# Reordering the query transposes on the tensor engine, and their copy and store on the scalar engine, within the phase-one pipeline

A Trainium2 kernel in raw Bass, reviewed for correctness before it was run.

## The reference

~~~python
import numpy as np
import jax
import jax.numpy as jnp
def _softmax(x, axis=-1):
    return jax.nn.softmax(x, axis=axis)
def _gelu(x):
    return jax.nn.gelu(x, approximate=True)
def _silu(x):
    return jax.nn.silu(x)
def _sigmoid(x):
    return jax.nn.sigmoid(x)
def _layernorm(x, axis=-1, eps=1e-05):
    m = jnp.mean(x, axis=axis, keepdims=True)
    v = jnp.var(x, axis=axis, keepdims=True)
    return (x - m) / jnp.sqrt(v + eps)
def _scatter_add(tgt, idx, src, axis=0):
    return tgt.at[idx].add(src)
def _segment_sum(src, seg, n):
    return jax.ops.segment_sum(src, seg, n)
kernel_name = 'mk_cond_resid_d4_seqx_r4_c012d0'
def setup_inputs(seed: int=0):
    np.random.seed(seed)
    _w = jnp.asarray
    def _rec_inputs():
        import jax
        import jax.numpy as jnp
        _rk = jax.random.key(seed)
        x = -0.000125 + 0.9999 * jax.random.normal(jax.random.fold_in(_rk, 1), (64, 64, 512), jnp.float32)
        _lenS = 64 - jax.random.randint(jax.random.fold_in(_rk, 7), (64,), 0, max(1, 64 // 4) + 1, jnp.int32)
        _lenS2 = 64 - jax.random.randint(jax.random.fold_in(_rk, 8), (64,), 0, max(1, 64 // 4) + 1, jnp.int32)
        itok_B_0_15 = jax.random.randint(jax.random.fold_in(_rk, 11), (64,), 0, 16, jnp.int32)
        itok_B_0_6 = jax.random.randint(jax.random.fold_in(_rk, 12), (64,), 0, 7, jnp.int32)
        itok_Bx257_0_4111 = jax.random.randint(jax.random.fold_in(_rk, 13), (64, 257), 0, 1028, jnp.int32)
        itok_B_37_3939 = jax.random.randint(jax.random.fold_in(_rk, 14), (64,), 37, 985, jnp.int32)
        itok_B_0_7 = jax.random.randint(jax.random.fold_in(_rk, 15), (64,), 0, 8, jnp.int32)
        fside_8xS_0 = -0.00162727 + 0.0609077 * jax.random.normal(jax.random.fold_in(_rk, 16), (8, 64), jnp.float32)
        return (x, itok_B_0_15, itok_B_0_6, itok_Bx257_0_4111, itok_B_37_3939, itok_B_0_7, fside_8xS_0)
    x, itok_B_0_15, itok_B_0_6, itok_Bx257_0_4111, itok_B_37_3939, itok_B_0_7, fside_8xS_0 = _rec_inputs()
    def _L0_cond_setup():
        import jax, jax.numpy as jnp
        import numpy as np
        key = jax.random.key(seed)
        k1, k2, k3, k4 = jax.random.split(key, 4)
        B, S, IN, OUT, E = (64, 64, 512, 512, 16)
        bound = 1.0 / np.sqrt(IN)
        x = jax.random.normal(k1, (B, S, IN), dtype=jnp.float32)
        idx = jax.random.randint(k2, (B,), 0, E, dtype=jnp.int64)
        W = jax.random.uniform(k3, (E, IN, OUT), dtype=jnp.float32, minval=-bound, maxval=bound)
        b = jnp.full((E, OUT), 0.1, dtype=jnp.float32)
        return {'x': x, 'id': idx, 'W': W, 'b': b}
    _L0_cond_all = _L0_cond_setup()
    _L0_cond_in = {k: v for k, v in _L0_cond_all.items() if k in ('W', 'b')}
    del _L0_cond_all
    def _L1_cond_setup():
        import jax, jax.numpy as jnp
        import numpy as np
        B, T, D_IN, D_OUT = (16, 512, 512, 512)
        N_ADAPTERS, RANK = (8, 16)
        key = jax.random.key(seed)
        k_x, k_w, k_a, k_b, k_s, k_idx = jax.random.split(key, 6)
        x = jax.random.normal(k_x, (B, T, D_IN), dtype=jnp.float32)
        W = jax.random.normal(k_w, (D_OUT, D_IN), dtype=jnp.float32) * (1.0 / np.sqrt(D_IN))
        A = jax.random.normal(k_a, (N_ADAPTERS, RANK, D_IN), dtype=jnp.float32) * 0.02
        Bm = jax.random.normal(k_b, (N_ADAPTERS, D_OUT, RANK), dtype=jnp.float32) * 0.02
        scalings = jnp.ones((N_ADAPTERS,), dtype=jnp.float32)
        adapter_idx = jax.random.randint(k_idx, (B,), 0, N_ADAPTERS, dtype=jnp.int32)
        return {'x': x, 'W': W, 'A': A, 'Bm': Bm, 'scalings': scalings, 'adapter_idx': adapter_idx}
    _L1_cond_all = _L1_cond_setup()
    _L1_cond_in = {k: v for k, v in _L1_cond_all.items() if k in ('W', 'A', 'Bm', 'scalings')}
    del _L1_cond_all
    def _L2_cond_setup():
        import jax, jax.numpy as jnp
        import numpy as np
        H, G, HD = (8, 4, 64)
        GSZ = H // G
        BLOCK = 16
        WINDOW = 256
        SCALE = 256.0 ** (-0.5)
        EPS = 1e-06
        THETA = 10000.0
        B, T, D = (16, 4, 512)
        NBLK = 257
        def _rms(x, scale):
            var = jnp.mean(x * x, axis=-1, keepdims=True)
            return x * jax.lax.rsqrt(var + EPS) * (1.0 + scale)
        def _rope(x, pos):
            half = HD // 2
            inv = 1.0 / THETA ** (jnp.arange(half, dtype=jnp.float32) / half)
            ang = pos[:, :, None].astype(jnp.float32) * inv
            cos = jnp.cos(ang)[:, None, :, :]
            sin = jnp.sin(ang)[:, None, :, :]
            x1, x2 = (x[..., :half], x[..., half:])
            return jnp.concatenate([x1 * cos - x2 * sin, x2 * cos + x1 * sin], axis=-1)
        key = jax.random.key(seed)
        ks = jax.random.split(key, 10)
        inv_d = 1.0 / np.sqrt(D)
        return {'x': jax.random.normal(ks[0], (B, T, D), jnp.float32), 'Wq': jax.random.normal(ks[1], (H * HD, D), jnp.float32) * inv_d, 'Wk': jax.random.normal(ks[2], (G * HD, D), jnp.float32) * inv_d, 'Wv': jax.random.normal(ks[3], (G * HD, D), jnp.float32) * inv_d, 'Wo': jax.random.normal(ks[4], (D, H * HD), jnp.float32) * inv_d, 'q_norm_scale': jax.random.normal(ks[5], (HD,), jnp.float32) * 0.02, 'k_norm_scale': jax.random.normal(ks[6], (HD,), jnp.float32) * 0.02, 'k_blocks': jax.random.normal(ks[7], (B * NBLK, G, BLOCK, HD), jnp.float32), 'v_blocks': jax.random.normal(ks[8], (B * NBLK, G, BLOCK, HD), jnp.float32), 'block_tables': jnp.arange(B * NBLK, dtype=jnp.int32).reshape(B, NBLK), 'kv_lens': jax.random.randint(ks[9], (B,), 0, 1024, dtype=jnp.int32)}
    _L2_cond_all = _L2_cond_setup()
    _L2_cond_in = {k: v for k, v in _L2_cond_all.items() if k in ('Wq', 'Wk', 'Wv', 'Wo', 'q_norm_scale', 'k_norm_scale', 'k_blocks', 'v_blocks')}
    del _L2_cond_all
    def _L3_cond_setup():
        import jax, jax.numpy as jnp
        import numpy as np
        B, C, T = (64, 64, 512)
        D, N = (64, 8)
        key = jax.random.key(seed)
        k_x, k_s, k_w, k_b = jax.random.split(key, 4)
        scale = 1.0 / np.sqrt(C)
        x = jax.random.normal(k_x, (B, C, T), dtype=jnp.float32)
        subjects = jax.random.randint(k_s, (B,), 0, N, dtype=jnp.int64)
        weights = jax.random.normal(k_w, (N, C, D), dtype=jnp.float32) * scale
        bias = jax.random.normal(k_b, (N, D), dtype=jnp.float32) * scale
        return {'x': x, 'subjects': subjects, 'weights': weights, 'bias': bias}
    _L3_cond_all = _L3_cond_setup()
    _L3_cond_in = {k: v for k, v in _L3_cond_all.items() if k in ('weights',)}
    del _L3_cond_all
    return {'x': x, 'itok_B_0_15': itok_B_0_15, 'itok_B_0_6': itok_B_0_6, 'itok_Bx257_0_4111': itok_Bx257_0_4111, 'itok_B_37_3939': itok_B_37_3939, 'itok_B_0_7': itok_B_0_7, 'fside_8xS_0': fside_8xS_0, 'L0_cond_W': _L0_cond_in['W'], 'L0_cond_b': _L0_cond_in['b'], 'L1_cond_W': _L1_cond_in['W'], 'L1_cond_A': _L1_cond_in['A'], 'L1_cond_Bm': _L1_cond_in['Bm'], 'L1_cond_scalings': _L1_cond_in['scalings'], 'L2_cond_Wq': _L2_cond_in['Wq'], 'L2_cond_Wk': _L2_cond_in['Wk'], 'L2_cond_Wv': _L2_cond_in['Wv'], 'L2_cond_Wo': _L2_cond_in['Wo'], 'L2_cond_q_norm_scale': _L2_cond_in['q_norm_scale'], 'L2_cond_k_norm_scale': _L2_cond_in['k_norm_scale'], 'L2_cond_k_blocks': _L2_cond_in['k_blocks'], 'L2_cond_v_blocks': _L2_cond_in['v_blocks'], 'L3_cond_weights': _L3_cond_in['weights']}
def reference(x, itok_B_0_15, itok_B_0_6, itok_Bx257_0_4111, itok_B_37_3939, itok_B_0_7, fside_8xS_0, L0_cond_W, L0_cond_b, L1_cond_W, L1_cond_A, L1_cond_Bm, L1_cond_scalings, L2_cond_Wq, L2_cond_Wk, L2_cond_Wv, L2_cond_Wo, L2_cond_q_norm_scale, L2_cond_k_norm_scale, L2_cond_k_blocks, L2_cond_v_blocks, L3_cond_weights):
    import jax
    import jax.numpy as jnp
    def _L0_cond_ref(x, id, W, b):
        import jax, jax.numpy as jnp
        import numpy as np
        Wg = W[id]
        bg = b[id]
        out = jnp.einsum('bsi,bio->bso', x, Wg) + bg[:, None, :]
        return out
    def _L1_cond_ref(x, W, A, Bm, scalings, adapter_idx):
        import jax, jax.numpy as jnp
        import numpy as np
        B, T, D_IN, D_OUT = (16, 512, 512, 512)
        N_ADAPTERS, RANK = (8, 16)
        H = jnp.einsum('btd,od->bto', x, W)
        A_b = A[adapter_idx]
        B_b = Bm[adapter_idx]
        s_b = scalings[adapter_idx]
        xa = jnp.einsum('btd,brd->btr', x, A_b)
        delta = jnp.einsum('btr,bor->bto', xa, B_b)
        delta = jax.lax.stop_gradient(delta * s_b[:, None, None])
        return H + delta
    def _L2_cond_ref(x, Wq, Wk, Wv, Wo, q_norm_scale, k_norm_scale, k_blocks, v_blocks, block_tables, kv_lens):
        import jax, jax.numpy as jnp
        import numpy as np
        H, G, HD = (8, 4, 64)
        GSZ = H // G
        BLOCK = 16
        WINDOW = 256
        SCALE = 256.0 ** (-0.5)
        EPS = 1e-06
        THETA = 10000.0
        B, T, D = (16, 4, 512)
        NBLK = 257
        def _rms(x, scale):
            var = jnp.mean(x * x, axis=-1, keepdims=True)
            return x * jax.lax.rsqrt(var + EPS) * (1.0 + scale)
        def _rope(x, pos):
            half = HD // 2
            inv = 1.0 / THETA ** (jnp.arange(half, dtype=jnp.float32) / half)
            ang = pos[:, :, None].astype(jnp.float32) * inv
            cos = jnp.cos(ang)[:, None, :, :]
            sin = jnp.sin(ang)[:, None, :, :]
            x1, x2 = (x[..., :half], x[..., half:])
            return jnp.concatenate([x1 * cos - x2 * sin, x2 * cos + x1 * sin], axis=-1)
        Bx, Tx, _ = x.shape
        q = jnp.einsum('btd,od->bto', x, Wq).reshape(Bx, Tx, H, HD).transpose(0, 2, 1, 3)
        k = jnp.einsum('btd,od->bto', x, Wk).reshape(Bx, Tx, G, HD).transpose(0, 2, 1, 3)
        v = jnp.einsum('btd,od->bto', x, Wv).reshape(Bx, Tx, G, HD).transpose(0, 2, 1, 3)
        q = _rms(q, q_norm_scale)
        k = _rms(k, k_norm_scale)
        pos = kv_lens[:, None] + jnp.arange(Tx, dtype=jnp.int32)
        q = _rope(q, pos)
        k = _rope(k, pos)
        slot = pos // BLOCK
        off = pos % BLOCK
        blk = jnp.take_along_axis(block_tables, slot, axis=1)
        k_blocks = k_blocks.at[blk, :, off, :].set(k.transpose(0, 2, 1, 3))
        v_blocks = v_blocks.at[blk, :, off, :].set(v.transpose(0, 2, 1, 3))
        k_all = k_blocks[block_tables].transpose(0, 2, 1, 3, 4).reshape(Bx, G, -1, HD)
        v_all = v_blocks[block_tables].transpose(0, 2, 1, 3, 4).reshape(Bx, G, -1, HD)
        S = k_all.shape[2]
        qg = q.reshape(Bx, G, GSZ, Tx, HD)
        scores = jnp.einsum('bghtd,bgsd->bghts', qg, k_all) * SCALE
        kpos = jnp.arange(S, dtype=jnp.int32)
        allowed = (kpos[None, None, :] <= pos[:, :, None]) & (kpos[None, None, :] > pos[:, :, None] - WINDOW)
        scores = jnp.where(allowed[:, None, None, :, :], scores, -jnp.inf)
        p = jax.nn.softmax(scores, axis=-1)
        o = jnp.einsum('bghts,bgsd->bghtd', p, v_all).reshape(Bx, H, Tx, HD)
        o = o.transpose(0, 2, 1, 3).reshape(Bx, Tx, H * HD)
        return jnp.einsum('bto,do->btd', o, Wo)
    def _L3_cond_ref(x, subjects, weights, bias):
        import jax, jax.numpy as jnp
        import numpy as np
        B, C, T = (64, 64, 512)
        D, N = (64, 8)
        w = weights[subjects]
        b = bias[subjects]
        out = jnp.einsum('bct,bcd->bdt', x, w)
        out = out + b[:, :, None]
        return out
    x = x + _L0_cond_ref(x, itok_B_0_15, L0_cond_W, L0_cond_b)
    x = x + _L1_cond_ref(x, L1_cond_W, L1_cond_A, L1_cond_Bm, L1_cond_scalings, itok_B_0_6)
    x = x + _L2_cond_ref(x, L2_cond_Wq, L2_cond_Wk, L2_cond_Wv, L2_cond_Wo, L2_cond_q_norm_scale, L2_cond_k_norm_scale, L2_cond_k_blocks, L2_cond_v_blocks, itok_Bx257_0_4111, itok_B_37_3939)
    x = x + _L3_cond_ref(x, itok_B_0_7, L3_cond_weights, fside_8xS_0)
    return x
_drawn_inputs = setup_inputs
def setup_inputs(seed=0):
    import zlib
    import numpy as np
    out = dict(_drawn_inputs(seed))
    spreads = {'L0_cond_b': (0.10000000149011612, 0.6), 'L1_cond_scalings': (1.0, 0.6)}
    factors = {'L2_cond_q_norm_scale': 8.0,
     'L2_cond_k_norm_scale': 64.0,
     'L2_cond_k_blocks': 3.181,
     'L2_cond_Wk': 4.945}
    for name, (base, spread) in spreads.items():
        noise = np.random.default_rng([zlib.crc32(name.encode()), seed]).standard_normal(out[name].shape)
        drawn = base * np.exp(spread * noise) if base else spread * noise
        out[name] = jnp.asarray(drawn.astype(out[name].dtype))
    for name, factor in factors.items():
        out[name] = (out[name] * factor).astype(out[name].dtype)
    return out
~~~

## The kernel before

This version passed the check below.

Parts that the change does not touch are left out, as marked.

~~~python
import concourse.bass as bass
from concourse import mybir
from contextlib import ExitStack
F32 = mybir.dt.float32
F32R = mybir.dt.float32r
I32 = mybir.dt.int32
ALU = mybir.AluOpType
ACT = mybir.ActivationFunctionType
AX = mybir.AxisListType
NB, T, D = 64, 64, 512
P = 128
DC = D // P
NP = NB // 2
NE, NA, RANK, NS = 16, 8, 16, 8
H, G, HD = 8, 4, 64
GP = G // 2
BLK, NSLOT, NBLK = 16, 257, 4112
WIN = 256
NK = WIN + T
KVD = 2 * G * HD
WSLOT = (WIN + T) // BLK + 1
WHALF = (WSLOT + 1) // 2
NWIN = 254
RUNS = T // BLK + 1
NRUN = NB * RUNS
REAL_COLS = (0, 12, 12 + RUNS * BLK, 12 + RUNS * BLK + NRUN, 12 + NA + RUNS * BLK + NRUN)
REALS = REAL_COLS[4] + 2 * HD
PREP_STEP = NP - 22
MERGE_PARTS = 4
ROW_STEP = NP - 5
EPS = 1e-6
ROLES = 3
ROLE_ROWS = ROLES * RANK
NONE = 60000
BIG = float(2.0 ** 100)
NEGLEN = WIN + WSLOT * BLK
BITS = 9
PAIR = 2
ROWLEN = NK + 2 ** BITS
KV_SLOTS = 8
KV_AHEAD = 2
KV_EARLY = 4
PACE = 3
PV_INCS = 1
WARM, WARM_X, WARM_T, WARM_Q, WARM_KEYS = 9, 6, 6, 24, 26
OWN = P
BANK = 512
S0 = (0, 3 * BANK - NK, NK, 3 * BANK - 2 * NK)
PLACE = (0, 1, 3, 2)
# ... lines 50 to 53 left out
def build(nc, a):
    ctx = ExitStack()
    with ctx:
        def sb(name, shape, dt=F32, scope=ctx):
            return scope.enter_context(nc.sbuf_tensor(name, shape, dt))
        def sem(name):
            return ctx.enter_context(nc.semaphore(name))
        old_pairs = a["kvrows"].rearrange("(q r) n -> q (r n)", r=PAIR)
        new_rows = nc.dram_tensor("new_rows", (NB * T, KVD), F32).ap()
        x2_dram = nc.dram_tensor("x2_dram", (NP, P, D), F32).ap()
        q_dram = nc.dram_tensor("q_dram", (NB, P, GP * P), F32).ap()
        writer = nc.dram_tensor("writer", (NBLK, BLK), I32).ap()
        tok_dram = nc.dram_tensor("tok_dram", (NB, RUNS * BLK), F32).ap()
        blk_dram = nc.dram_tensor("blk_dram", (NB, RUNS), F32).ap()
# ... lines 68 to 153 left out
        banks = ctx.enter_context(nc.psum_tensor("banks", [P, 8 * BANK], F32))
# ... lines 155 to 202 left out
        SMALL_DMAS = 2
        IN_DMAS = 5
        TOK_PARTS = 4
        PAIR_DMAS = 5
# ... lines 207 to 214 left out
        COLUMN_PARTS, WHOLE = ((0, D // 2), (D // 2, D)), ((0, D),)
        def is_last(pair):
            return isinstance(pair, int) and pair == NP - 1
        def on(n, lag, count):
            return not isinstance(n, int) or 0 <= n - lag < count
        def wait(eng, semaphore, value):
            if not isinstance(value, int) or value > 0:
                eng.wait_ge(semaphore, value)
        waits_passed = {"pool": sem("pool_waits_passed"), "dve": sem("dve_waits_passed")}
        def wait_alone(eng, name, semaphore, value):
            wait(eng, semaphore, value)
            if not isinstance(value, int):
                eng.sem_inc(waits_passed[name], 1)
        block = ctx.enter_context(nc.Block())
        @block.sync
        def _(sp):
# ... lines 231 to 320 left out
            def load_queries(b, s):
                wait(sp, s_done, b * G - 3 * G if not isinstance(b, int) or b >= 4 else 0)
                if isinstance(b, int) and b == NB - 2:
                    sp.wait_ge(st_q[1], NP // 2 * 16)
# ... lines 325 to 353 left out
        def _(pool):
# ... lines 355 to 380 left out
            SIDE = {PREP_STEP + 3 * MERGE_PARTS: store_writers}
            for n in range(3):
                SIDE[PREP_STEP + 3 * MERGE_PARTS + 1 + n] = lambda n=n: load_writers(4 * n, 4 * n + 4)
            def phase_one(k, j, s):
# ... lines 385 to 398 left out
                if isinstance(k, int) and k == 2:
                    sum_x_bias(2, 1, 0)
                if on(k, -1, NP) and not (isinstance(k, int) and k == 1):
                    sum_x_bias(k + 1, j + s, 1 - s)
                if on(k, 0, NP):
# ... lines 404 to 470 left out
        def _(pe):
# ... lines 472 to 483 left out
                else:
                    pe.wait_ge(ld_w0[2 * s], 16 * (j + 1))
                    pe.wait_ge(ld_w0[2 * s + 1], 16 * (j + 1))
                wait(pe, x1_ready, k)
                for c in range(DC):
                    if isinstance(k, int) and k == 0 and c == DC // 2:
                        pe.wait_ge(ld_w0[0], 16)
                        pe.wait_ge(ld_w0[1], 16)
                    for h in range(2):
                        last = nc.tensor.matmul(ps_l0[T * h:T * h + T, :], xt[:, s, c, T * h:T * h + T],
                                                w0[:, 2 * s + h, c * D:(c + 1) * D], start=(c == 0), stop=(c == DC - 1))
                last.then_inc(l0_done, 1)
                if isinstance(k, int) and k == 0:
                    warm_up(WARM_X)
            def transpose_x2(k, r):
                pe.wait_ge(x2_ready, k)
                wait(pe, x2lo_ready, k - 1)
                for c in range(DC):
                    last = nc.tensor.transpose(ps_t2[:, c * P:(c + 1) * P], x2[:, r, c * P:(c + 1) * P], ident[:, :])
                last.then_inc(t2_done, 1)
            def adapt_down(k, s):
                pe.wait_ge(pa_ready, k + 1)
                pe.wait_ge(x1t_ready, k + 1)
                wait(pe, xa_ready, k)
                if isinstance(k, int) and k == NP - 1:
                    pe.wait_ge(idx_ready, 1)
                for c in range(DC):
                    for h in range(2):
                        last = nc.tensor.matmul(ps_la[T * h:T * h + T, 0:T], pair_a[:, s, h, c, :], x1t[:, c, T * h:T * h + T],
                                                start=(c == 0), stop=(c == DC - 1))
                last.then_inc(la_done, 1)
            def project_inputs(k, s):
                if isinstance(k, int) and k == NP:
                    pe.wait_ge(x2hi_ready, k)
                    pe.wait_ge(ab_ready, k - 1)
                    pe.wait_ge(sqv_ready, k - 1)
                    for ps_out, n0, done in ((ps_kv, D, kv_done), (ps_q, 0, qkv_done)):
                        for x_part, w_part in ((x2t_hi, wqkv_hi), (x2t_hi, wqkv_lo), (x2t_lo, wqkv_hi)):
                            if x_part is x2t_lo:
                                pe.wait_ge(x2lo_ready, k)
                            for c in range(DC):
                                last = nc.tensor.matmul(ps_out[:, :], x_part[:, c, :], w_part[:, c, n0:n0 + D],
                                                        start=(c == 0 and x_part is x2t_hi and w_part is wqkv_hi),
                                                        stop=(c == DC - 1 and x_part is x2t_lo))
                        last.then_inc(done, 1)
                elif on(k, 1, NP):
                    pe.wait_ge(x2hi_ready, k)
                    wait(pe, ab_ready, k - 1)
                    wait(pe, sqv_ready, k - 1)
                    if isinstance(k, int) and k == 1:
                        pe.wait_ge(w_hi_ready, 2)
                    for ps_out, n0 in ((ps_q, 0), (ps_kv, D)):
                        if isinstance(k, int) and k == 1 and n0 == D:
                            pe.wait_ge(w_hi_ready, 3)
                        for c in range(DC):
                            nc.tensor.matmul(ps_out[:, :], x2t_hi[:, c, :], wqkv_hi[:, c, n0:n0 + D], start=(c == 0), stop=False)
                    pe.wait_ge(x2lo_ready, k)
                    if isinstance(k, int) and k == 1:
                        pe.wait_ge(wqkv_lo_ready, 1)
                    for ps_out, n0 in ((ps_q, 0), (ps_kv, D)):
                        if n0 == D and on(k, 0, NP) and not (isinstance(k, int) and k == 1):
                            adapt_down(k, s)
                        if isinstance(k, int) and k == 1 and n0 == D:
                            pe.wait_ge(wqkv_lo_ready, 2)
                        for c in range(DC):
                            nc.tensor.matmul(ps_out[:, :], x2t_lo[:, c, :], wqkv_hi[:, c, n0:n0 + D], start=False, stop=False)
                        for c in range(DC):
                            last = nc.tensor.matmul(ps_out[:, :], x2t_hi[:, c, :], wqkv_lo[:, c, n0:n0 + D], start=False, stop=(c == DC - 1))
                    last.then_inc(qkv_done, 1)
            def transpose_queries(k, s):
                if isinstance(k, int) and k == NP + 1:
                    pe.wait_ge(q_last, 1)
                else:
                    pe.wait_ge(rot_ready, k - 1)
                wait(pe, qt_ready, k - 2)
                for c in range(DC):
                    last = nc.tensor.transpose(ps_t3[:, c * P:(c + 1) * P], q_rot[:, s, c * P:(c + 1) * P], ident[:, :])
                last.then_inc(t3_done, 1)
            def phase_one(k, j, s):
                r = 1 - s
                if isinstance(k, int) and k == 1:
                    transpose_x2(k, r)
                    project_inputs(k, s)
                    experts(k, j, s)
                else:
                    if on(k, 0, NP):
                        experts(k, j, s)
                    if on(k, 1, NP):
                        transpose_x2(k, r)
                if isinstance(k, int) and k == NP - 1:
                    pe.wait_ge(rows_ready, 1)
                    pe.wait_ge(xa_ready, NP - 1)
                    for c in range(2):
                        nc.tensor.transpose(ps_la[:, (1 + c) * P:(2 + c) * P], rows[0][:, c:WIN:PAIR], ident[:, :])
                    nc.tensor.transpose(ps_la[:, P + WIN:], rows[0][:, WIN:WIN + P], ident[:, :]).then_inc(idx_t, 1)
                if on(k, 2, NP) and not (isinstance(k, int) and k == NP):
                    transpose_queries(k, s)
                if on(k, 0, NP):
                    pe.wait_ge(x1_ready, k + 1)
                    wait(pe, x1hi_ready, k)
                    if isinstance(k, int) and k == 0:
                        pe.wait_ge(ld_ident, 16)
                    for c in range(DC):
                        last = nc.tensor.transpose(ps_t1[:, c * P:(c + 1) * P], x1[:, s, c * P:(c + 1) * P], ident[:, :])
                    last.then_inc(t1_done, 1)
                    if isinstance(k, int) and k == 0:
                        warm_up(WARM_T)
                if not (isinstance(k, int) and k == 1):
                    project_inputs(k, s)
                if isinstance(k, int) and k == NP:
                    transpose_queries(k, s)
                    pe.wait_ge(x1_ready, NP)
                    keep_warm(WARM_Q)
                if on(k, 0, NP):
                    if isinstance(k, int) and k < 2:
                        adapt_down(k, s)
                    wait(pe, x2_ready, k)
                    if isinstance(k, int) and k == 0:
                        pe.wait_ge(w_hi_ready, 1)
                        pe.wait_ge(w1_lo_ready, 1)
                    pe.wait_ge(x1hi_ready, k + 1)
                    pe.wait_ge(x1lo_ready, k + 1)
                    for x_part, w_part in ((x1t_hi, w1_hi), (x1t_hi, w1_lo), (x1t_lo, w1_hi)):
                        for c in range(DC):
                            nc.tensor.matmul(ps_l1[:, :], x_part[:, c, :], w_part[:, c, :],
                                             start=(c == 0 and x_part is x1t_hi and w_part is w1_hi), stop=False)
                    pe.wait_ge(xa_ready, k + 1)
                    pe.wait_ge(pb_ready, k + 1)
                    nc.tensor.matmul(ps_l1[:, :], xa_parts[:, :], pair_b_parts[:, :], start=False, stop=True).then_inc(h_done, 1)
            loop(pe, phase_one, 2, 4, NP + 2, NP - 2)
            pe.wait_ge(idx_ready, 1)
            pe.wait_ge(x2_ready, NP)
            pe.wait_ge(ab_ready, NP)
            pe.wait_ge(sqv_ready, NP)
            pe.wait_ge(qt_ready, NP)
            own_kt = ps_kt[:, 0:T + NK].rearrange("p (n t) -> p n t", t=T)[:, 0::5, :]
            def transpose_keys(b, j, s, p):
                if p == 0:
                    pe.wait_ge(g_old[s], 16 * (j + 1))
                    pe.wait_ge(g_new[s], 48 * (j + 1))
                wait(pe, kt_ready, 2 * b + p)
                for c in range(2):
                    nc.tensor.transpose(ps_kt[:, T + c * P:T + (c + 1) * P], kv[:, s, c, p * P:(p + 1) * P], ident[:, :])
                last = nc.tensor.transpose(own_kt, kv[:, s, 2, p * P:(p + 1) * P], ident[:, :])
                last.then_inc(kt_done, 1)
            keep_warm(WARM_KEYS)
            for p in range(GP):
                transpose_keys(0, 0, 0, p)
            def phase_two(b, j, s):
                r = (s - 1) % KV_SLOTS
                first_half, second_half = s % 2 == 1 and on(b, 3, NB), s % 2 == 0 and on(b, 4, NB)
                pair = (b // 2 if isinstance(b, int) else j * (KV_SLOTS // 2) + s // 2) - (1 if s % 2 else 2)
                pair_s = (s // 2 + s % 2) % 2
                def scores():
                    pe.wait_ge(ld_q[s % 4], 16 * (j * 2 + s // 4 + 1))
                    wait(pe, sm_ready, G * b)
                    pe.wait_ge(kt_ready, 2 * b + 2)
                    def piece(g, n0, n1):
                        r0, k0 = HD * (g % 2), T * (1 - PLACE[g] % 2)
                        return nc.tensor.matmul(banks[:, S0[g] + n0:S0[g] + n1], q_in[r0:r0 + HD, s % 4, g // 2, :],
                                                kt[r0:r0 + HD, s % 2, g // 2, k0 + n0:k0 + n1], start=True, stop=True)
                    piece(2, BANK - NK, NK).then_inc(s_shared, 1)
                    piece(1, 0, NK).then_inc(s_done, 1)
                    piece(0, 0, NK).then_inc(s_done, 1)
                    piece(3, P, NK)
                    piece(2, 0, BANK - NK).then_inc(s_done, 1)
                    pe.wait_ge(s_shared, b + 1)
                    piece(3, 0, P).then_inc(s_done, 1)
                def transpose_probs():
                    pe.wait_ge(prob_ready, G * b)
                    wait(pe, pt2_ready, b - 1)
                    for p in range(GP):
                        last = nc.tensor.transpose(ps_pt2[:, p * P:(p + 1) * P], prob[:, r % 2, (5 * p + 2) * P:(5 * p + 3) * P], ident[:, :])
                    last.then_inc(pt_done, 1)
                    wait(pe, ot_ready, b - 1)
                    for p, copied in ((0, pt0_ready), (1, pt1_ready)):
                        wait(pe, copied, b - 1)
                        for q in range(2):
                            for c in range(2):
                                last = nc.tensor.transpose(ps_pt[p][:, (q * 2 + c) * P:(q * 2 + c + 1) * P],
                                                           prob[:, r % 2, (5 * p + 3 * q + c) * P:(5 * p + 3 * q + c + 1) * P], ident[:, :])
                        last.then_inc(pt_done, 1)
                def values():
                    pe.wait_ge(pt0_ready, b)
                    pe.wait_ge(pt1_ready, b)
                    pe.wait_ge(pt2_ready, b)
                    for p in range(GP):
                        for c in range(2):
                            for q in range(2):
                                v0 = G * HD + (2 * p + q) * HD
                                nc.tensor.matmul(ps_o[p][HD * q:HD * q + HD, :], kv[:, r, c, v0:v0 + HD], pt[:, p, PLACE[2 * p + q] % 2, c, :],
                                                 start=(c == 0), stop=False, skip_group_check=True)
                    for q in range(2):
                        for p in range(GP):
                            v0, e = G * HD + (2 * p + q) * HD, PLACE[2 * p + q] % 2
                            last = nc.tensor.matmul(ps_o[p][HD * q:HD * q + HD, :], kv[T * e:T * e + T, r, 2, v0:v0 + HD],
                                                    pt2[T * e:T * e + T, p, :], start=False, stop=True, skip_group_check=True)
                    last.then_inc(pv_done, 1)
                def project(chunks, out, n0=0, n1=D):
                    for c in chunks:
                        for n, (o_part, w_part) in enumerate(((ot_hi, wo_hi), (ot_hi, wo_lo), (ot_lo, wo_hi))):
                            last = nc.tensor.matmul(out[:, n0:n1], o_part[:, pair_s, c, :], w_part[:, c, n0:n1],
                                                    start=(c == 0 and n == 0), stop=(c == DC - 1 and n == 2))
                    return last
                if on(b, 0, NB):
                    scores()
                if on(b, -1, NB):
                    transpose_keys(b + 1, j + (s == KV_SLOTS - 1), (s + 1) % KV_SLOTS, 0)
                behind_probs = isinstance(b, int) and b == NB
                if second_half and not behind_probs and not is_last(pair):
                    project(range(DC // 2, DC), ps_x).then_inc(wo_done, 1)
                if on(b, 1, NB):
                    transpose_probs()
                if second_half and behind_probs:
                    project(range(DC // 2, DC), ps_x).then_inc(wo_done, 1)
                if on(b, -1, NB):
                    transpose_keys(b + 1, j + (s == KV_SLOTS - 1), (s + 1) % KV_SLOTS, 1)
                if first_half:
                    pe.wait_ge(ot_ready, 2 * pair + 2)
                    if isinstance(b, int) and b == 3:
                        pe.wait_ge(wo_hi_ready, 1)
                        pe.wait_ge(wo_lo_ready, DC)
                    if is_last(pair):
                        for i, (n0, n1) in enumerate(COLUMN_PARTS):
                            project(range(DC), ps_last[i], n0, n1).then_inc(wo_done, 1)
                    else:
                        wait(pe, x4_ready, pair)
                        project(range(DC // 2), ps_x)
                if behind_probs:
                    values()
                if second_half:
                    pe.wait_ge(ld_pair[pair_s], PAIR_DMAS * 16 * (j * 2 + s // 4))
                    for i, (n0, n1) in enumerate(COLUMN_PARTS if is_last(pair) else WHOLE):
                        pe.wait_ge(x3_ready, pair + 1 + i)
                        nc.tensor.matmul((ps_mix[i] if is_last(pair) else ps_x)[:, n0:n1], bd[:, pair_s, :], x3[:, pair_s, n0:n1],
                                         start=True, stop=True).then_inc(l3_done, 1)
                if on(b, 1, NB) and not behind_probs:
                    values()
            loop(pe, phase_two, KV_SLOTS, KV_SLOTS, NB + 3, NB - KV_SLOTS)
        @block.scalar
        def _(act):
            act.dma_start(numbers[:, :], a["numbers"]).then_inc(ld_small, 16)
            act.dma_start(reals[:, :], a["reals"]).then_inc(ld_small, 16)
            act.wait_ge(ld_w1, 16)
            nc.scalar.activation(w1_hi[:, :, :], w1_stage, ACT.Copy).then_inc(w_hi_ready, 1)
            def take_adapters(k, s):
                for h in range(2):
                    n = act.value_load(ids_sb[0:1, 3, bass.ds(k * 2 + h, 1)], min_val=0, max_val=NA - 1)
                    act.dma_start(pair_b[T * h:T * h + ROLE_ROWS, s, :], a["lb"][bass.ds(n, 1)].rearrange("o q d -> (o q) d")).then_inc(
                        ld_pb[s], 16)
                    last = nc.scalar.activation(
                        pair_a[:, s, h, :, 0:ROLE_ROWS].rearrange("p c (q r) -> p c q r", r=RANK),
                        lora_a[:, :, bass.ds(n * RANK, RANK)].unsqueeze(2).to_broadcast([P, DC, ROLES, RANK]), ACT.Copy,
                        scale=scaling[:, bass.ds(n, 1)])
                last.then_inc(pa_ready, 1)
            def round_adapters(k, j, s):
                act.wait_ge(ld_pb[s], 2 * 16 * (j + 1))
                wait(act, pb_ready, k)
                nc.scalar.activation(pair_b_hi[:, :], pair_b[:, s, :], ACT.Copy).then_inc(pb_hi_ready, 1)
            act.wait_ge(ld_ids, 16)
            act.wait_ge(ld_small, 2 * 16)
            act.wait_ge(pb_set, 2)
            act.wait_ge(ld_la, 16)
            for k in range(2):
                take_adapters(k, k)
            round_adapters(0, 0, 0)
            def copy_queries(k, j, s):
                act.wait_ge(t3_done, k - 1)
                wait(act, st_q[s], 16 * j - 16)
                nc.scalar.activation(q_t[:, s, :, :, :], ps_t3[:, :].rearrange("p (c h t) -> p h c t", c=DC, h=2),
                                     ACT.Copy).then_inc(qt_ready, 1)
            def store_queries(k, s):
                act.wait_ge(qt_ready, k - 1)
                act.dma_start(q_dram[bass.ds(k * 2 - 4, 2)].rearrange("h p n -> p h n"),
                              q_t[:, s, :, :, :].rearrange("p h c t -> p h (c t)")).then_inc(st_q[s], 16)
            def phase_one(k, j, s):
                r = 1 - s
                if on(k, 1, NP):
                    act.wait_ge(t2_done, k)
                    wait(act, qkv_done, k - 1)
                    nc.scalar.activation(x2t_hi[:, :, :].rearrange("p c t -> p (c t)"), ps_t2[:, :], ACT.Copy).then_inc(x2hi_ready, 1)
                if on(k, 2, NP) and not (isinstance(k, int) and k == NP):
                    copy_queries(k, j, s)
                if on(k, 0, NP):
                    act.wait_ge(t1_done, k + 1)
                    wait(act, h_done, k)
                    nc.scalar.activation(x1t_hi[:, :, :].rearrange("p c t -> p (c t)"), ps_t1[:, :], ACT.Copy).then_inc(x1hi_ready, 1)
                    nc.scalar.activation(x1t[:, :, :].rearrange("p c t -> p (c t)"), ps_t1[:, :], ACT.Copy).then_inc(x1t_ready, 1)
                if on(k, 0, NP):
                    act.wait_ge(la_done, k + 1)
                    wait(act, xa_ready, k)
                    nc.scalar.activation(xa_hi[:, :], ps_la[:, 0:T], ACT.Copy).then_inc(xa_hi_ready, 1)
                if isinstance(k, int) and k == 0:
                    act.wait_ge(ld_wq, 16)
                    nc.scalar.activation(wqkv_hi[:, :, 0:D], wqkv_stage[:, :, 0:D], ACT.Copy).then_inc(w_hi_ready, 1)
                if isinstance(k, int) and k == 0:
                    act.wait_ge(ld_wkv, 2 * 16)
                    nc.scalar.activation(wqkv_hi[:, :, D:], wqkv_stage[:, :, D:], ACT.Copy).then_inc(w_hi_ready, 1)
                if on(k, 2, NP) and not (isinstance(k, int) and k == NP):
                    store_queries(k, s)
                if isinstance(k, int) and k == NP:
                    act.wait_ge(kv_done, 1)
                    act.wait_ge(ss_ready, k - 1)
                    nc.scalar.activation(sq[:, 8:12, :].rearrange("p g d -> p (g d)"), ps_kv[:, 0:256], ACT.Square).then_inc(sqk_ready, 1)
                    act.wait_ge(st_kv[r], 16 * (j - 1 + s))
                    nc.scalar.activation(kv_out[:, r, 256:512], ps_kv[:, 256:512], ACT.Copy).then_inc(v_ready, 1)
                    act.wait_ge(qkv_done, k)
                    nc.scalar.activation(sq[:, 0:8, :].rearrange("p g d -> p (g d)"), ps_q[:, :], ACT.Square).then_inc(sqv_ready, 1)
                    copy_queries(k, j, s)
                    store_queries(k, s)
                elif on(k, 1, NP):
                    act.wait_ge(qkv_done, k)
                    wait(act, ss_ready, k - 1)
                    nc.scalar.activation(sq[:, 0:8, :].rearrange("p g d -> p (g d)"), ps_q[:, :], ACT.Square)
                    nc.scalar.activation(sq[:, 8:12, :].rearrange("p g d -> p (g d)"), ps_kv[:, 0:256], ACT.Square)
                    wait(act, st_kv[r], 16 * (j - 1 + s))
                    nc.scalar.activation(kv_out[:, r, 256:512], ps_kv[:, 256:512], ACT.Copy).then_inc(sqv_ready, 1)
                if on(k, -1, NP):
                    round_adapters(k + 1, j + s, 1 - s)
                if on(k, -2, NP):
                    take_adapters(k + 2, s)
            loop(act, phase_one, 2, 4, NP + 1, NP - 2)
            act.wait_ge(ld_wo, 16)
            act.wait_ge(h_done, NP)
            act.wait_ge(qkv_done, NP)
            nc.scalar.activation(wo_hi[:, :, :], wo_stage, ACT.Copy).then_inc(wo_hi_ready, 1)
            phase_one(NP + 1, (NP + 1) // 2, (NP + 1) % 2)
            def copy_keys(b, s, p):
                act.wait_ge(kt_done, 2 * b + p + 1)
                wait(act, s_done, G * b - G if not isinstance(b, int) or b >= 2 else 0)
                nc.scalar.activation(kt[:, s % 2, p, :], ps_kt[:, 0:T + NK], ACT.Copy).then_inc(kt_ready, 1)
            for p in range(GP):
                copy_keys(0, 0, p)
            def phase_two(b, j, s):
                def exps(g):
                    act.wait_ge(sm_ready, G * b + g + 1)
                    wait(act, pt_done, 3 * b - 3)
                    nc.scalar.activation(prob[:, s % 2, PLACE[g] * NK:(PLACE[g] + 1) * NK], sm[:, s % 2, g, :], ACT.Exp, bias=neg_max[:, s % 2, g:g + 1],
                                         scale=-1.0, accum_out=row_sum[:, s % 2, g:g + 1]).then_inc(e_ready, 1)
                def copy_second():
                    act.wait_ge(pt_done, 3 * b)
                    wait(act, pv_done, b - 1)
                    nc.scalar.activation(pt[:, 1, :, :, :].rearrange("p q c t -> p (q c t)"), ps_pt[1][:, :], ACT.Copy).then_inc(pt1_ready, 1)
                def copy_own():
                    act.wait_ge(pt_done, 3 * b - 2)
                    nc.scalar.activation(pt2[:, :, :].rearrange("p q t -> p (q t)"), ps_pt2[:, 0:GP * P], ACT.Copy).then_inc(pt2_ready, 1)
                if on(b, -1, NB):
                    copy_keys(b + 1, s + 1, 0)
                ramp = isinstance(b, int) and b < 4
                early = 1 if s % 2 == 1 or ramp else G
                if on(b, 0, NB):
                    for g in range(early):
                        exps(g)
                if on(b, 1, NB):
                    copy_own()
                    copy_second()
                if ramp:
                    copy_keys(b + 1, s + 1, 1)
                if on(b, 0, NB):
                    for g in range(early, G):
                        exps(g)
                if not ramp and on(b, -1, NB):
                    copy_keys(b + 1, s + 1, 1)
                if on(b, 1, NB):
                    pair = (b - 1) // 2 if isinstance(b, int) else j * 2 + (s - 1) // 2
                    h = (s - 1) % 2
                    act.wait_ge(pv_done, b)
                    wait(act, wo_done, pair - 1)
                    nc.scalar.activation(ot_hi[:, ((s - 1) % 4) // 2, :, T * h:T * h + T].rearrange("p (g c) t -> p g c t", g=GP),
                                         o_view, ACT.Copy).then_inc(othi_ready, 1)
            loop(act, phase_two, 4, 4, NB + 1, NB - 4)
        @block.vector
        def _(dve):
            chain = [0]
            def link(ins):
                chain[0] += 1
                ins.then_inc(dv, 1)
                dve.wait_ge(dv, chain[0])
            V = nc.vector
            BCOL, ACOL, BROW, R0, TCOL, BPART = 0, 1, 2, 3, 6, 7
            dve.wait_ge(ld_small, SMALL_DMAS * 16)
            link(V.tensor_scalar(icol[:, 1:2], own_len, BLK - 1, None, ALU.bitwise_and))
            link(V.tensor_scalar(icol[:, 2:3], own_len, float(WIN), 0.0, ALU.subtract, ALU.max))
            link(V.tensor_scalar(icol[:, 3:4], icol[:, 2:3], 4, None, ALU.logical_shift_right))
            link(V.tensor_scalar(icol[:, 6:7], own_len, 4, None, ALU.logical_shift_right))
            link(V.tensor_tensor(icol[:, 4:5], icol[:, 3:4], fcols[:, BROW:BROW + 1], ALU.add))
            V.tensor_tensor(icol[:, 5:6], icol[:, 6:7], fcols[:, BROW:BROW + 1], ALU.add).then_inc(win_idx_ready, 1)
            link(V.tensor_scalar(scol[:, 1:2], own_len, float(WIN), None, ALU.is_ge))
            link(V.tensor_tensor(scol[:, 2:3], scol[:, 1:2], icol[:, 1:2], ALU.mult))
            link(V.scalar_tensor_tensor(icol[:, 7:8], own_len, float(WIN), scol[:, 2:3], ALU.min, ALU.add))
            link(V.tensor_scalar(icol[:, 8:9], icol[:, 7:8], 1, None, ALU.bitwise_and))
            link(V.tensor_copy(bits[:, 0:1], icol[:, 8:9]))
            link(V.tensor_tensor(icol[:, 7:8], icol[:, 7:8], icol[:, 8:9], ALU.add))
            for n in range(1, BITS):
                link(V.tensor_scalar(icol[:, 8:9], icol[:, 7:8], n, 1, ALU.logical_shift_right, ALU.bitwise_and))
                link(V.tensor_copy(bits[:, n:n + 1], icol[:, 8:9]))
            link(V.tensor_copy(scol[:, 3:4], icol[:, 1:2]))
            link(V.tensor_scalar(tmp1[:, :], mrow[:, :], scol[:, 3:4], None, ALU.subtract))
            link(V.tensor_scalar(tok1[:, :], tmp1[:, :], fcols[:, BCOL:BCOL + 1], None, ALU.add))
            link(V.scalar_tensor_tensor(tok1[:, :], tmp1[:, :], 0.0, tok1[:, :], ALU.is_ge, ALU.mult))
            link(V.scalar_tensor_tensor(tok1[:, :], tmp1[:, :], float(T - 1), tok1[:, :], ALU.is_le, ALU.mult))
            for h in range(2):
                link(V.tensor_scalar(xa_parts[T * h:T * h + T, T - T * h:P - T * h], mrow[T * h:T * h + T, 0:T], 0.0, None, ALU.mult))
            link(V.tensor_scalar(first_key[:, :], kvl_row[:, :], -1.0, float(WIN), ALU.mult, ALU.add))
            link(V.tensor_scalar(first_key[:, :], first_key[:, :], fcols[:, TCOL:TCOL + 1], None, ALU.max))
            link(V.tensor_scalar(odd_i[:, :], kvl_row[:, :], 1, None, ALU.bitwise_and))
            link(V.tensor_scalar(odd[:, :], odd_i[:, :], 1.0, None, ALU.mult))
            link(V.tensor_tensor(first_key[:, :], first_key[:, :], odd[:, :], ALU.subtract))
            link(V.tensor_scalar(beyond[:, :], odd[:, :], BIG, None, ALU.mult))
            link(V.tensor_scalar(gain_in[:, :, :], gain_in[:, :, :], 1.0, None, ALU.add))
            for w, g in ((0, -1.0 / 16.0), (1, 1.0)):
                for f, half, sign in ((0, 0, 1.0), (1, 1, 1.0), (2, 1, -1.0), (3, 0, 1.0)):
                    link(V.tensor_scalar(gains[:, w, f, :], gain_in[:, w, 32 * half:32 * half + 32], g * sign, None, ALU.mult))
# ... lines 897 to 981 left out
            SIDE = {2: take_tables, ROW_STEP: make_rows, NP - 1: take_indices}
# ... lines 983 to 1006 left out
            def phase_one(k, j, s):
# ... lines 1008 to 1013 left out
                if isinstance(k, int) and k == 0:
                    dve.wait_ge(w_hi_ready, 1)
                    V.tensor_tensor(w1_lo[:, :, :], w1_stage, w1_hi[:, :, :].bitcast(F32), ALU.subtract).then_inc(w1_lo_ready, 1)
                if on(k, 1, NP) and not (isinstance(k, int) and k == 1):
                    split_x2(k)
                if on(k, 0, NP):
# ... lines 1020 to 1128 left out
def kernel(x, itok_B_0_15, itok_B_0_6, itok_Bx257_0_4111, itok_B_37_3939, itok_B_0_7, fside_8xS_0, L0_cond_W, L0_cond_b,
# ... lines 1130 to 1134 left out
    A = np.ascontiguousarray
# ... lines 1136 to 1145 left out
    arrays = {
# ... lines 1147 to 1154 left out
        "lb": A(np.tile(np.asarray(L1_cond_Bm).transpose(0, 2, 1), (1, ROLES, 1))),
# ... lines 1156 to 1177 left out
    arrays.update({
# ... lines 1179 to 1185 left out
        "numbers": A(np.concatenate([np.tile(kvl, 2)[:, None], np.broadcast_to(kvl, (P, NB))], axis=1)),
# ... lines 1187 to 1192 left out
    aps = {n: nc.dram_tensor("in_" + n, v.shape, mybir.dt.from_np(v.dtype), kind="ExternalInput").ap() for n, v in arrays.items()}
    aps["out"] = nc.dram_tensor("out", (NP, P, D), F32, kind="ExternalOutput").ap()
# ... lines 1195 to 1198 left out
~~~

## The change

Phase one handles one pair of batches per step, and the rotated queries of pair k-2 are transposed, copied out of PSUM and stored to `q_dram` at step k. The change moves this work off the head of the step. The tensor engine now runs `transpose_queries` after `project_inputs`, so the x1 transposes and the projections no longer queue behind the rotation. The scalar engine runs `copy_queries` and `store_queries` after the squares and the value copy, so the copies that feed matmuls are issued first.

~~~diff
--- before.py
+++ after.py
@@ -575,10 +575,8 @@
                     pe.wait_ge(xa_ready, NP - 1)
                     for c in range(2):
                         nc.tensor.transpose(ps_la[:, (1 + c) * P:(2 + c) * P], rows[0][:, c:WIN:PAIR], ident[:, :])
                     nc.tensor.transpose(ps_la[:, P + WIN:], rows[0][:, WIN:WIN + P], ident[:, :]).then_inc(idx_t, 1)
-                if on(k, 2, NP) and not (isinstance(k, int) and k == NP):
-                    transpose_queries(k, s)
                 if on(k, 0, NP):
                     pe.wait_ge(x1_ready, k + 1)
                     wait(pe, x1hi_ready, k)
                     if isinstance(k, int) and k == 0:
@@ -589,10 +587,11 @@
                     if isinstance(k, int) and k == 0:
                         warm_up(WARM_T)
                 if not (isinstance(k, int) and k == 1):
                     project_inputs(k, s)
+                if on(k, 2, NP):
+                    transpose_queries(k, s)
                 if isinstance(k, int) and k == NP:
-                    transpose_queries(k, s)
                     pe.wait_ge(x1_ready, NP)
                     keep_warm(WARM_Q)
                 if on(k, 0, NP):
                     if isinstance(k, int) and k < 2:
@@ -761,10 +760,8 @@
                 if on(k, 1, NP):
                     act.wait_ge(t2_done, k)
                     wait(act, qkv_done, k - 1)
                     nc.scalar.activation(x2t_hi[:, :, :].rearrange("p c t -> p (c t)"), ps_t2[:, :], ACT.Copy).then_inc(x2hi_ready, 1)
-                if on(k, 2, NP) and not (isinstance(k, int) and k == NP):
-                    copy_queries(k, j, s)
                 if on(k, 0, NP):
                     act.wait_ge(t1_done, k + 1)
                     wait(act, h_done, k)
                     nc.scalar.activation(x1t_hi[:, :, :].rearrange("p c t -> p (c t)"), ps_t1[:, :], ACT.Copy).then_inc(x1hi_ready, 1)
@@ -778,10 +775,8 @@
                     nc.scalar.activation(wqkv_hi[:, :, 0:D], wqkv_stage[:, :, 0:D], ACT.Copy).then_inc(w_hi_ready, 1)
                 if isinstance(k, int) and k == 0:
                     act.wait_ge(ld_wkv, 2 * 16)
                     nc.scalar.activation(wqkv_hi[:, :, D:], wqkv_stage[:, :, D:], ACT.Copy).then_inc(w_hi_ready, 1)
-                if on(k, 2, NP) and not (isinstance(k, int) and k == NP):
-                    store_queries(k, s)
                 if isinstance(k, int) and k == NP:
                     act.wait_ge(kv_done, 1)
                     act.wait_ge(ss_ready, k - 1)
                     nc.scalar.activation(sq[:, 8:12, :].rearrange("p g d -> p (g d)"), ps_kv[:, 0:256], ACT.Square).then_inc(sqk_ready, 1)
@@ -797,8 +792,11 @@
                     nc.scalar.activation(sq[:, 0:8, :].rearrange("p g d -> p (g d)"), ps_q[:, :], ACT.Square)
                     nc.scalar.activation(sq[:, 8:12, :].rearrange("p g d -> p (g d)"), ps_kv[:, 0:256], ACT.Square)
                     wait(act, st_kv[r], 16 * (j - 1 + s))
                     nc.scalar.activation(kv_out[:, r, 256:512], ps_kv[:, 256:512], ACT.Copy).then_inc(sqv_ready, 1)
+                    if on(k, 2, NP):
+                        copy_queries(k, j, s)
+                        store_queries(k, s)
                 if on(k, -1, NP):
                     round_adapters(k + 1, j + s, 1 - s)
                 if on(k, -2, NP):
                     take_adapters(k + 2, s)
~~~

## The check

The check is the build for the chip, then a run in the instruction-level simulator with its race detector on. The run must end, and the outputs must be finite and agree with the reference within bounds. The ways it can end:

A. it passes
B. a data race: two accesses to the same memory (SBUF, PSUM or DRAM) that nothing orders, a PSUM bank conflict among them
C. a semaphore race: a wait that different increments can meet, or an increment or clear that is not ordered with a wait and can change what the wait sees
D. deadlock or hang: instructions wait on each other for ever, whether the build finds the cycle, the simulator stops, or the run times out
E. NaN or inf turns up in an output or on the way
F. wrong values: finite, but they differ from the reference by more than the check allows
G. a read of memory that was never written or still holds another tile's data, or an access out of bounds
H. the build refuses the kernel: no space, an operand or instruction that the hardware rules do not allow, or a check of the builder such as low-precision accumulation
I. the chip stops the program with an error

## The review, before the run

**Tensor engine, steady steps (k = 2..NP-1).** The new order is experts, x2 transposes, x1 transposes, `project_inputs`, `transpose_queries`, then the L1 matmuls. `transpose_queries(k)` waits for `rot_ready >= k-1`. It formerly met that wait ahead of `project_inputs(k)`, so the rotation cannot depend on that projection, and waiting later closes no cycle.

**`ps_t3`.** The tensor engine writes it after `wait(pe, qt_ready, k - 2)`, and the scalar engine reads it after `act.wait_ge(t3_done, k - 1)`. Both are direct waits and still match copies made at steps 2..k-1. Safe.

**`q_rot`.** The code that writes `q_rot` is not shown. Slot reuse needs the transpose of the step two earlier, and in program order that still precedes the next projection. No new hazard is visible.

**`q_t`.** `wait(act, st_q[s], 16 * j - 16)` covers the j-1 earlier stores of that parity. `act.wait_ge(qt_ready, k - 1)` orders the store after its copy. Safe.

**Scalar engine, steady steps.** `copy_queries(k)` needs `transpose_queries(k)`, which needs `project_inputs(k)`. That in turn needs `x2hi_ready`, `x1t_ready` and `pa_ready`. The first two are raised earlier in scalar step k, and `pa_ready` was raised at step k-2. `round_adapters(k+1)` comes after the copy but only feeds step k+1. No cycle.

**Other scalar buffers.** `x1t_hi`, `xa_hi`, `sq` and `kv_out` keep their own waits. Operands, shapes and dtypes are unchanged, so numerics and build rules are not at risk.

**Drain steps.** The place that deserves the least trust is the new home of the scalar copy. The removed lines stood at step level under `on(k, 2, NP)`, which holds for k = 2..NP+1. The new lines are indented inside `elif on(k, 1, NP):`, which holds for integer k = 1..NP only. The branch above it takes k == NP and keeps its own `copy_queries` and `store_queries`.

The scalar loop runs k = 0..NP, and the last step is called separately as `phase_one(NP + 1, (NP + 1) // 2, (NP + 1) % 2)`. With NP = 32 and k = 33:
- `on(33, 1, 32)` asks 0 <= 32 < 32, which is false.
- `k == NP` is false.
- The `on` tests with lags 0, -1 and -2 are all false.

The call therefore emits nothing, and pair 31 is neither copied nor stored.

The tensor engine does transpose that pair. At k = 33 its `if on(k, 2, NP):` is at step level and 0 <= 31 < 32 holds, so `t3_done` reaches 32.

**Counts.**
- `qt_ready` used to get 30 increments from k = 2..31, one at k = 32 and one at k = 33, making 32. It now stops at 31.
- After its loop the tensor engine executes `pe.wait_ge(qt_ready, NP)`, which needs 32. In the shown code only `copy_queries` raises this semaphore, so the wait is never met.
- `st_q[1]` was raised at steps 3, 5, ..., 33, which is 16 stores and 256. It now ends at 240, while `load_queries` at b = NB-2 waits for `NP // 2 * 16` = 256. The queries of batches 62 and 63 would not exist either.

**How it shows.** The tensor engine stops before `keep_warm(WARM_KEYS)` and the first `transpose_keys`, so `kt_done` stays 0. The scalar engine runs through its empty step 33 and stops in `copy_keys(0, 0, 0)` at `act.wait_ge(kt_done, 2 * b + p + 1)`. Phase two never starts. The missing store cannot first show as stale `q_dram` data, because the tensor engine is blocked before any scores.

The symbolic loop body hides this, since `on` returns true for a non-integer k. Only the unrolled tail differs.

Chances: A 2%, B 2%, C 1%, D 92%, E 0.5%, F 1%, G 1%, H 0.5%, I 0%.

Forecast: D.

## The result

The version deadlocked.

~~~text
DeadlockException: Deadlock detected!
simulate(): machine quiescent with 64 timeline(s) still parked — deadlock:
  core 0 I-1101: parked on SemWait { wait: SyncWait { sync_type: semaphore, id: 206, ant_name: Some("s_done"), wait_mode: sem_ge_imm, wait_value: Some(4), wait_reg: None }, receive_overhead_ns: 0 }
  core 0 I-2118: parked on SemWait { wait: SyncWait { sync_type: semaphore, id: 206, ant_name: Some("s_done"), wait_mode: sem_ge_imm, wait_value: Some(1), wait_reg: None }, receive_overhead_ns: 8 }
  core 0 I-3988: parked on DeviceAcquire { device: Engine { engine: PE, component: WAIT_STAGE }, role: OTHER, parts: DeviceParts { mask: 65535, mode: 0 } }
  core 0 I-3988: parked on SemWait { wait: SyncWait { sync_type: semaphore, id: 164, ant_name: Some("qt_ready"), wait_mode: sem_ge_imm, wait_value: Some(32), wait_reg: None }, receive_overhead_ns: 29 }
  core 0 I-3989: parked on DeviceAcquire { device: Engine { engine: PE, component: WAIT_STAGE }, role: OTHER, parts: DeviceParts { mask: 65535, mode: 0 } }
  core 0 I-3990: parked on DeviceAcquire { device: Engine { engine: PE, component: WAIT_STAGE }, role: OTHER, parts: DeviceParts { mask: 65535, mode: 0 } }
  core 0 I-3991: parked on DeviceAcquire { device: Engine { engine: PE, component: WAIT_STAGE }, role: OTHER, parts: DeviceParts { mask: 65535, mode: 0 } }
  core 0 I-3992: parked on DeviceAcquire { device: Engine { engine: PE, component: WAIT_STAGE }, role: OTHER, parts: DeviceParts { mask: 65535, mode: 0 } }
  core 0 I-3993: parked on DeviceAcquire { device: Engine { engine: PE, component: WAIT_STAGE }, role: OTHER, parts: DeviceParts { mask: 65535, mode: 0 } }
  core 0 I-3994: parked on DeviceAcquire { device: Engine { engine: PE, component: WAIT_STAGE }, role: OTHER, parts: DeviceParts { mask: 65535, mode: 0 } }
  core 0 I-3995: parked on DeviceAcquire { device: Engine { engine: PE, component: WAIT_STAGE }, role: OTHER, parts: DeviceParts { mask: 65535, mode: 0 } }
  core 0 I-4002: parked on DeviceAcquire { device: Engine { engine: PE, component: WAIT_STAGE }, role: OT
~~~

## The repair

A later version passed the same check. Against the failing version:

~~~diff
--- before.py
+++ after.py
@@ -787,21 +787,21 @@
                     copy_queries(k, j, s)
                     store_queries(k, s)
                 elif on(k, 1, NP):
                     act.wait_ge(qkv_done, k)
                     wait(act, ss_ready, k - 1)
                     nc.scalar.activation(sq[:, 0:8, :].rearrange("p g d -> p (g d)"), ps_q[:, :], ACT.Square)
                     nc.scalar.activation(sq[:, 8:12, :].rearrange("p g d -> p (g d)"), ps_kv[:, 0:256], ACT.Square)
                     wait(act, st_kv[r], 16 * (j - 1 + s))
                     nc.scalar.activation(kv_out[:, r, 256:512], ps_kv[:, 256:512], ACT.Copy).then_inc(sqv_ready, 1)
-                    if on(k, 2, NP):
-                        copy_queries(k, j, s)
-                        store_queries(k, s)
+                if on(k, 2, NP) and not (isinstance(k, int) and k == NP):
+                    copy_queries(k, j, s)
+                    store_queries(k, s)
                 if on(k, -1, NP):
                     round_adapters(k + 1, j + s, 1 - s)
                 if on(k, -2, NP):
                     take_adapters(k + 2, s)
             loop(act, phase_one, 2, 4, NP + 1, NP - 2)
             act.wait_ge(ld_wo, 16)
             act.wait_ge(h_done, NP)
             act.wait_ge(qkv_done, NP)
             nc.scalar.activation(wo_hi[:, :, :], wo_stage, ACT.Copy).then_inc(wo_hi_ready, 1)
~~~

## Why

**The fault.** It lies in where the scalar engine's `copy_queries(k, j, s)` and `store_queries(k, s)` were put back. The removed lines stood at step level under `if on(k, 2, NP) and not (isinstance(k, int) and k == NP):`. The new ones are nested inside `elif on(k, 1, NP):`. The inner `if on(k, 2, NP):` holds for integer k = 2..33, but the outer test holds only for k = 1..32, and k = 32 is taken by the `k == NP` branch above it. Step 33 therefore has no home for the copy.

**The lost step.** After its loop the scalar engine calls `phase_one(NP + 1, (NP + 1) // 2, (NP + 1) % 2)`, with k = 33, j = 16, s = 1. In the old version that call emitted the copy and store of pair 31 and nothing else. In the new version every test that step 33 reaches in `phase_one` fails, since `on(33, 1, 32)` asks 0 <= 32 < 32. The call emits nothing.

**The count.** Copies of k = 2..31 raise `qt_ready` 30 times, and the `k == NP` branch raises it once more. The total is 31. In the shown code no other instruction raises it.

**The waits, in code order:**
- On the tensor engine, step 33 still runs `transpose_queries`. Its `wait(pe, qt_ready, k - 2)` needs 31, which is reached. After the loop comes `pe.wait_ge(qt_ready, NP)`, which needs 32. The first `transpose_keys` stands after that wait.
- On the scalar engine, the empty step-33 call comes first, then `copy_keys(0, 0, 0)`, which waits for `kt_done >= 1`. In the shown code only `transpose_keys` raises `kt_done`.

The tensor engine thus waits for an increment that the program no longer contains. This is not a cycle of mutual waits. The scalar engine, by the code, and the owners of the two `s_done` waits starve behind it.

**The message.** I-3988 is parked on `qt_ready` with `wait_value: Some(32)`, and also on the wait stage of `engine: PE`. In the shown code `pe.wait_ge(qt_ready, NP)` is the only tensor-engine wait on `qt_ready` for 32. The following I-3989 and later entries are queued for the same wait stage. The two `s_done` waits are consequences, because `scores` never runs. The value 4 fits `load_queries` at b = 4 (4·4 − 3·4), but the message names no engine for it.

**The repair.** It moves the two calls out one level and restores `if on(k, 2, NP) and not (isinstance(k, int) and k == NP):`. Step 33 again copies, bringing `qt_ready` to 32. It also stores, bringing `st_q[1]` from 240 to the 256 that `load_queries` awaits at b = NB-2. The exclusion of k == NP prevents a second copy at step 32, where the branch above already makes one.

This is a cure. The missing work is done again, and no wait was lowered. The new order on steady steps is unchanged by the repair, as is the tensor engine's part of the change. Since the repaired version passed, neither was at fault.

**Not settled.** The report is cut off, so the scalar engine's own wait on `kt_done` is inferred from the code. The owner of the `s_done >= 1` wait is not shown.

## On a chip

Yes: the semaphore can never reach 32, so the tensor engine would wait for ever and the run would end in a timeout. This rests on the counts in the code and on the Trainium skill's page "Debugging Trainium Hangs", which names unsatisfiable semaphore waits as a cause of kernel-level hangs; no chip run is shown.

## The review in hindsight

The review was right and named both the cause and the wait at its root. The deciding step was comparing the range of the enclosing test with the range of the moved test: "The removed lines stood at step level under `on(k, 2, NP)`, which holds for k = 2..NP+1." It then evaluated the separate call for k = 33 and found that the call emits nothing. Counting `qt_ready` to 31 against `pe.wait_ge(qt_ready, NP)` turned the lost step into a definite hang, and the tool reported that wait, with the value 32.

One sentence is too broad: "Phase two never starts." It holds for the tensor engine and, by the code, for the scalar engine. Two other waits are parked on `s_done`, at 4 and at 1, and the 4 matches `load_queries` for batch 4. At least one other engine had therefore probably gone ahead into work for phase two. The forecast does not depend on it.

## What to carry to other kernels

When work is moved in a software pipeline, compare the trips of its new enclosing condition with those of the old one, above all in drain steps that are called separately after a loop. A guard nested under a narrower guard silently loses trips, and a symbolic loop body in which the guard is always true does not show it. Then recount every semaphore the moved work raises against the final waits that ask for the full total, on every engine.
